# A change to a kernel

A Trainium2 kernel in Tile. Each change is traced through the code before it is run; then its result is given, and at the end why.

## The kernel

This version passes the check below.

~~~python
from contextlib import ExitStack
import concourse.bass as bass
import concourse.tile as tile
from concourse import mybir
from concourse._compat import with_exitstack
from concourse.masks import make_identity
F32 = mybir.dt.float32
BF16 = mybir.dt.bfloat16
I32 = mybir.dt.int32
AF = mybir.ActivationFunctionType
OP = mybir.AluOpType
AX = mybir.AxisListType
PE = mybir.EngineType.PE
P = 128
N = 3125
D = 128
E = 53125
NB = (N + P - 1) // P
NP = NB * P
TAIL = N - (NB - 1) * P
BANK = 512
BPB = BANK // P
NCH = (NB + BPB - 1) // BPB
EP = 125
EC = E // EP
NT = (E + NB * (P - 1)) // P
NT = (NT + 7) // 8 * 8
REC = 4
GRP = 8
RB = 2 * BANK
EPS = 1e-5
@with_exitstack
def gnn_kernel(ctx: ExitStack, tc: tile.TileContext, a: dict, out: bass.AP):
    nc = tc.nc
    R8 = a["L1_gnn_W"].shape[0]
    R16, NBASE = a["L2_gnn_comp"].shape
    NL = a["L0_gnn_W1"].shape[0]
    DE = a["edge_attr_32"].shape[1]
    const = ctx.enter_context(tc.tile_pool(name="const", bufs=1))
    dram = ctx.enter_context(tc.tile_pool(name="dram", bufs=1, space=bass.MemoryType.DRAM))
    psum = ctx.enter_context(tc.tile_pool(name="psum", bufs=1, space=bass.MemoryType.PSUM))
    PS = psum.tile([P, NCH, BANK], F32, name="PS")
    acc = PS.rearrange("p k c -> p (k c)")
    aux = psum.tile([P, BANK], F32, name="aux")
    slots = dram.tile([P * NT, REC], F32, name="slots")
    xtab = [dram.tile([NP, D], F32, name=f"xtab{l}") for l in range(NL)]
    t8 = dram.tile([NP * R8, D], F32, name="t8")
    t16 = dram.tile([NP * R16, D], F32, name="t16")
    g8 = dram.tile([NP * R8, D], F32, name="g8")
    ident = const.tile([P, P], F32, name="ident")
    make_identity(nc, ident)
    iota_row = const.tile([P, P], F32, name="iota_row")
    nc.gpsimd.iota(iota_row, pattern=[[1, P]], base=0, channel_multiplier=0,
                   allow_small_or_imprecise_dtypes=True)
    iota_p = const.tile([P, 1], F32, name="iota_p")
    nc.gpsimd.iota(iota_p, pattern=[[0, 1]], base=0, channel_multiplier=1,
                   allow_small_or_imprecise_dtypes=True)
    zeros = const.tile([P, BANK], F32, name="zeros")
    nc.vector.memset(zeros, 0.0)
    ones = const.tile([P, P], F32, name="ones")
    nc.vector.memset(ones, 1.0)
    eps = const.tile([P, 1], F32, name="eps")
    nc.vector.memset(eps, EPS)
    x_sb = const.tile([P, NB, D], F32, name="x_sb")
    xT = const.tile([P, NP], F32, name="xT")
    dl = const.tile([P, NT], F32, name="dl")
    srcI = const.tile([P, NT], I32, name="srcI")
    t8I = const.tile([P, NT], I32, name="t8I")
    t16I = const.tile([P, NT], I32, name="t16I")
    w_e = const.tile([P, NT], F32, name="w_e")
    r8 = const.tile([P, NT, R8], F32, name="r8")
    cinv = const.tile([P, NB * R8], F32, name="cinv")
    deg = const.tile([P, NB], F32, name="deg")
    boff = const.tile([1, 2, NT], I32, name="boff")
    def load(name, shape, src):
        t = const.tile(shape, src.dtype, name=name)
        nc.scalar.dma_start(t, src)
        return t
    def row(ap, n):
        return bass.AP(tensor=ap.tensor, offset=ap.offset, ap=[[0, P], [1, n]])
    with tc.tile_pool(name="bins", bufs=1) as bp:
        raw = {}
        for n_, eng in (("dst", nc.sync), ("src", nc.scalar), ("edge_type_8", nc.sync), ("edge_type_16", nc.scalar)):
            raw[n_] = bp.tile([EP, EC], I32, name=f"raw_{n_}")
            eng.dma_start(raw[n_], a[n_].rearrange("(p c) -> p c", p=EP))
        empty = bp.tile([P, NT, REC], F32, name="empty")
        nc.gpsimd.memset(empty, 0.0)
        nc.gpsimd.memset(empty[:, :, 1:2], -1.0)
        lanes = slots.rearrange("(p t) w -> p t w", p=P)
        nc.sync.dma_start(lanes, empty)
        nc.vector.memset(x_sb[:, NB - 1, :], 0.0)
        nc.sync.dma_start(x_sb[:, :NB - 1, :], a["x"][:(NB - 1) * P, :].rearrange("(b p) d -> p b d", p=P))
        nc.sync.dma_start(x_sb[:TAIL, NB - 1, :], a["x"][(NB - 1) * P:, :])
        meta = bp.tile([EP, EC, REC], F32, name="meta")
        blkI = bp.tile([EP, EC], I32, name="blkI")
        nc.vector.tensor_scalar(blkI, raw["dst"], 7, None, op0=OP.arith_shift_right)
        blk = bp.tile([EP, EC], F32, name="blk")
        nc.vector.tensor_copy(blk, blkI)
        dstf = bp.tile([EP, EC], F32, name="dstf")
        nc.vector.tensor_copy(dstf, raw["dst"])
        nc.vector.tensor_copy(meta[:, :, 0], raw["src"])
        nc.vector.scalar_tensor_tensor(meta[:, :, 1], blk, -float(P), dstf, op0=OP.mult, op1=OP.add)
        nc.vector.tensor_copy(meta[:, :, 2], raw["edge_type_8"])
        nc.vector.tensor_copy(meta[:, :, 3], raw["edge_type_16"])
        inb = bp.tile([EP, NB, EC], BF16, name="inb")
        nc.vector.tensor_tensor(inb, blk.unsqueeze(1).to_broadcast([EP, NB, EC]),
                                iota_row[:EP, :NB].unsqueeze(2).to_broadcast([EP, NB, EC]), OP.is_equal)
        rank = bp.tile([EP, NB, EC], F32, name="rank")
        for b in range(NB):
            nc.vector.tensor_tensor_scan(rank[:, b, :], inb[:, b, :], zeros[:EP, :EC], 0.0, OP.add, OP.add)
        cnt = bp.tile([EP, NB], F32, name="cnt")
        nc.vector.tensor_copy(cnt, rank[:, :, EC - 1])
        before = bp.tile([P, P], F32, name="before")
        nc.vector.tensor_scalar(before, iota_row, iota_p, None, op0=OP.is_gt)
        nc.tensor.matmul(PS[:EP, 0, :NB], before[:EP, :EP], cnt, start=True, stop=True)
        nc.tensor.matmul(PS[:, 1, :NB], ones[:EP, :], cnt, start=True, stop=True)
        padI = bp.tile([P, NB], I32, name="padI")
        nc.vector.tensor_scalar(padI, PS[:, 1, :NB], float(P - 1), None, op0=OP.add)
        ntI = bp.tile([P, NB], I32, name="ntI")
        nc.vector.tensor_scalar(ntI, padI, 7, None, op0=OP.arith_shift_right)
        ntf = bp.tile([P, NB], F32, name="ntf")
        nc.vector.tensor_copy(ntf, ntI)
        tend = bp.tile([P, NB], F32, name="tend")
        nc.vector.tensor_tensor_scan(tend, ntf, zeros[:, :NB], 0.0, OP.add, OP.add)
        base = bp.tile([P, NB], F32, name="base")
        nc.vector.tensor_sub(base, tend, ntf)
        nc.vector.tensor_scalar(base, base, float(P), -1.0, op0=OP.mult, op1=OP.add)
        nc.vector.tensor_add(base[:EP], base[:EP], PS[:EP, 0, :NB])
        nc.vector.tensor_tensor(rank, rank, base[:EP].unsqueeze(2).to_broadcast([EP, NB, EC]), OP.add)
        nc.vector.tensor_tensor(rank, rank, inb, OP.mult)
        pos = bp.tile([EP, EC], F32, name="pos")
        nc.vector.tensor_reduce(pos, rank.rearrange("p b c -> p c b"), AX.X, OP.add)
        posI = bp.tile([EP, EC], I32, name="posI")
        nc.vector.tensor_copy(posI, pos)
        tileI = bp.tile([EP, EC], I32, name="tileI")
        nc.vector.tensor_scalar(tileI, posI, 7, None, op0=OP.arith_shift_right)
        nc.vector.tensor_scalar(posI, posI, P - 1, None, op0=OP.bitwise_and)
        rowI = bp.tile([EP, EC], I32, name="rowI")
        nc.vector.scalar_tensor_tensor(rowI, posI, float(NT), tileI, op0=OP.mult, op1=OP.add)
        for c in range(EC):
            st = nc.gpsimd.indirect_dma_start(
                out=slots[:, :], out_offset=bass.IndirectOffsetOnAxis(ap=rowI[:, c:c + 1], axis=0),
                in_=meta[:, c, :], in_offset=None)
            tc.declare_no_dep(st.ins, group="scatter", reason="each edge has a slot of its own")
            tc.add_to_no_dep_group("scatter", st.ins)
        iota_t = bp.tile([1, NT], F32, name="iota_t")
        nc.gpsimd.iota(iota_t, pattern=[[1, NT]], base=0, channel_multiplier=0,
                       allow_small_or_imprecise_dtypes=True)
        tb = bp.tile([1, NT], F32, name="tb")
        nc.vector.memset(tb, 0.0)
        for b in range(NB - 1):
            nc.vector.scalar_tensor_tensor(tb, iota_t, tend[0:1, b:b + 1], tb, op0=OP.is_ge, op1=OP.add)
        nc.vector.tensor_scalar(boff[:, 0, :], tb, float(P), None, op0=OP.mult)
        nc.vector.tensor_scalar(boff[:, 1, :], tb, float(R8), None, op0=OP.mult)
        W1 = load("W1", [P, NL, D], a["L0_gnn_W1"].rearrange("l i o -> i l o"))
        W2 = load("W2", [P, NL, D], a["L0_gnn_W2"].rearrange("l i o -> i l o"))
        with nc.allow_non_contiguous_dma(reason="a few columns"):
            b1 = load("b1", [P, NL], a["L0_gnn_b1"].rearrange("l o -> o l"))
            compT = load("compT", [NBASE, R16], a["L2_gnn_comp"].rearrange("r b -> b r"))
        b2 = load("b2", [P, NL * D], row(a["L0_gnn_b2"], NL * D))
        rW = load("rW", [P, R8, D], a["L1_gnn_W"].rearrange("r i o -> i r o"))
        root = load("root", [P, D], a["L1_gnn_root"])
        rbias = load("rbias", [1, D], a["L1_gnn_bias"].rearrange("(a o) -> a o", a=1))
        aw1s = load("aw1s", [P, D], a["L2_gnn_attn_w1"][0:D, :])
        aw1d = load("aw1d", [P, D], a["L2_gnn_attn_w1"][D:2 * D, :])
        aw1e = load("aw1e", [2 * DE, D], a["L2_gnn_attn_w1"][2 * D:2 * D + 2 * DE, :])
        ab1 = load("ab1", [1, D], a["L2_gnn_attn_b1"].rearrange("(a o) -> a o", a=1))
        aw2 = load("aw2", [P, D], row(a["L2_gnn_attn_w2"], D))
        ab2 = load("ab2", [P, 1], row(a["L2_gnn_attn_b2"], 1))
        upd = load("upd", [P, D], a["L2_gnn_update"])
        gW = load("gW", [P, R8, D], a["L3_gnn_W"].rearrange("r i o -> i r o"))
        gbias = load("gbias", [P, R8 * D], row(a["L3_gnn_bias_term"], R8 * D))
        ggw = load("ggw", [P, R8 * D], row(a["L3_gnn_gate_weight"], R8 * D))
        ggb = load("ggb", [P, R8], row(a["L3_gnn_gate_bias"], R8))
        gloop = load("gloop", [P, D], a["L3_gnn_loop_weight"])
        esrc = load("esrc", [R16, 1], a["src"][0:R16].rearrange("(p o) -> p o", o=1))
        edst = load("edst", [R16, 1], a["dst"][0:R16].rearrange("(p o) -> p o", o=1))
        ea = const.tile([R16, 2 * DE], F32, name="ea")
        nc.scalar.dma_start(ea[:, :DE], a["edge_attr_32"][0:R16, :])
        nc.scalar.dma_start(ea[:, DE:], a["edge_attr_32_n2"][0:R16, :])
        m = bp.tile([P, NT, REC], F32, name="m")
        nc.sync.dma_start(m, lanes)
        nc.vector.tensor_copy(srcI, m[:, :, 0])
        nc.vector.tensor_copy(dl, m[:, :, 1])
        nc.vector.tensor_tensor(r8, m[:, :, 2].unsqueeze(2).to_broadcast([P, NT, R8]),
                                iota_row[:, :R8].unsqueeze(1).to_broadcast([P, NT, R8]), OP.is_equal)
        nc.vector.scalar_tensor_tensor(t8I, m[:, :, 0], float(R8), m[:, :, 2], op0=OP.mult, op1=OP.add)
        nc.vector.scalar_tensor_tensor(t16I, m[:, :, 0], float(R16), m[:, :, 3], op0=OP.mult, op1=OP.add)
    gat = ctx.enter_context(tc.tile_pool(name="gat", bufs=16))
    ohp = ctx.enter_context(tc.tile_pool(name="ohp", bufs=6))
    big = ctx.enter_context(tc.tile_pool(name="big", bufs=1))
    wk = ctx.enter_context(tc.tile_pool(name="wk", bufs=3))
    bases = ctx.enter_context(tc.tile_pool(name="bases", bufs=1))
    def blocks(j):
        b0 = j * BPB
        return b0, min(BPB, NB - b0)
    def chunk(j, nb):
        return PS[:, j, :nb * P].rearrange("p (k d) -> p k d", d=P)
    def by_block(table):
        return table.rearrange("(b p) d -> p b d", p=P)
    def offsets(t0, which, most):
        _, v = nc.values_load_multi_w_load_instructions(
            boff[0:1, which, t0:t0 + GRP], engines=[PE], min_val=0, max_val=most,
            skip_runtime_bounds_check_because="a count of at most NB - 1 blocks, times a constant")
        return v
    def gather(dst, table, idx):
        nc.gpsimd.indirect_dma_start(out=dst, out_offset=None, in_=table,
                                     in_offset=bass.IndirectOffsetOnAxis(ap=idx, axis=0))
    def aggregate(table, idx, weight=None, feature_major=False, beside=None):
        for t0 in range(0, NT, GRP):
            off = offsets(t0, 0, (NB - 1) * P)
            hots = []
            for t in range(t0, t0 + GRP):
                xg = gat.tile([P, D], F32, name="xg")
                gather(xg, table, idx[:, t:t + 1])
                oh = ohp.tile([P, P], F32, name="oh")
                if weight is None:
                    nc.vector.tensor_scalar(oh, iota_row, dl[:, t:t + 1], None, op0=OP.is_equal)
                else:
                    nc.vector.tensor_scalar(oh, iota_row, dl[:, t:t + 1], weight[:, t:t + 1], op0=OP.is_equal,
                                            op1=OP.mult)
                l, r = (xg, oh) if feature_major else (oh, xg)
                nc.tensor.matmul(acc[:, bass.ds(off[t - t0], P)], l, r, start=False, stop=t == NT - 1,
                                 skip_group_check=True)
                hots.append(oh)
            if beside is not None:
                beside(t0, hots)
    def count(t0, hots):
        off = offsets(t0, 1, (NB - 1) * R8)
        for t in range(t0, t0 + GRP):
            nc.tensor.matmul(aux[:, bass.ds(off[t - t0], R8)], hots[t - t0], r8[:, t, :], start=False,
                             stop=t == NT - 1, skip_group_check=True)
    def means(t0, hots):
        off = offsets(t0, 1, (NB - 1) * R8)
        w0 = 2 * P
        for u in range(t0, t0 + GRP, 2):
            for k in range(2):
                nc.tensor.transpose(aux[:, k * P:(k + 1) * P], dl[:, u + k:u + k + 1].to_broadcast([P, P]), ident)
            ohT = ohp.tile([P, 2, P], F32, name="ohT", bufs=3)
            nc.vector.tensor_scalar(ohT.rearrange("p k e -> p (k e)"), aux[:, :2 * P], iota_p, None, op0=OP.is_equal)
            for k in range(2):
                s = w0 + (u + k - t0) * R8
                nc.tensor.matmul(aux[:, s:s + R8], ohT[:, k, :], cinv[:, bass.ds(off[u + k - t0], R8)],
                                 start=True, stop=True)
        ws = wk.tile([P, GRP, R8], F32, name="ws")
        nc.vector.tensor_tensor(ws, aux[:, w0:w0 + GRP * R8].rearrange("p (t r) -> p t r", r=R8),
                                r8[:, t0:t0 + GRP, :], OP.mult)
        nc.vector.tensor_reduce(w_e[:, t0:t0 + GRP], ws, AX.X, OP.add)
    def layer_norm(r, dst, nb):
        s = wk.tile([P, BPB], F32, name="ln_s")
        nc.vector.tensor_reduce(s[:, :nb], r, AX.X, OP.add)
        nc.vector.tensor_scalar(s[:, :nb], s[:, :nb], 1.0 / D, None, op0=OP.mult)
        nc.vector.tensor_tensor(r, r, s[:, :nb].unsqueeze(2).to_broadcast([P, nb, D]), OP.subtract)
        sq = wk.tile([P, BPB, D], F32, name="ln_sq")
        nc.scalar.activation(sq[:, :nb, :], r, AF.Square)
        v = wk.tile([P, BPB], F32, name="ln_v")
        nc.vector.tensor_reduce(v[:, :nb], sq[:, :nb, :], AX.X, OP.add)
        nc.scalar.activation(v[:, :nb], v[:, :nb], AF.Sqrt, bias=eps, scale=1.0 / D)
        nc.vector.reciprocal(v[:, :nb], v[:, :nb])
        nc.vector.tensor_tensor(dst, r, v[:, :nb].unsqueeze(2).to_broadcast([P, nb, D]), OP.mult)
    def transpose_x(j):
        b0, nb = blocks(j)
        for k in range(nb):
            nc.tensor.transpose(PS[:, j, k * P:(k + 1) * P], x_sb[:, b0 + k, :], ident)
        nc.scalar.copy(xT[:, b0 * P:(b0 + nb) * P], PS[:, j, :nb * P])
    def residual(j):
        b0, nb = blocks(j)
        r = wk.tile([P, BPB, D], F32, name="res", bufs=4)
        nc.vector.scalar_tensor_tensor(r[:, :nb], chunk(j, nb), 0.0, x_sb[:, b0:b0 + nb, :], op0=OP.max, op1=OP.add)
        return r
    def relation_table(w, table, finish):
        wide = w.shape[1] * D
        wf = w.rearrange("p r o -> p (r o)")
        rows = table.rearrange("(n r) o -> n (r o)", r=w.shape[1])
        i = 0
        for b in range(NB):
            for c in range(0, wide, RB):
                k0 = i % 3 * 2
                for k in range(2):
                    nc.tensor.matmul(PS[:, k0 + k, :], xT[:, b * P:(b + 1) * P],
                                     wf[:, c + k * BANK:c + (k + 1) * BANK], start=True, stop=True)
                to = wk.tile([P, RB], F32, name="to", bufs=4)
                finish(to, PS[:, k0:k0 + 2, :].rearrange("p k c -> p (k c)"))
                (nc.sync if i % 2 else nc.scalar).dma_start(rows[b * P:(b + 1) * P, c:c + RB], to)
                i += 1
    def plain(to, ps):
        nc.scalar.copy(to[:, :BANK], ps[:, :BANK])
        nc.vector.tensor_copy(to[:, BANK:], ps[:, BANK:])
    wrel = const.tile([P, R16, D], F32, name="wrel")
    def relation_weights():
        oc = D // 8
        for o0 in range(0, D, oc):
            ws = bases.tile([NBASE, D, oc], F32, name="wsrc")
            nc.sync.dma_start(ws, a["L2_gnn_weight"][:, :, o0:o0 + oc])
            for o in range(oc):
                nc.tensor.matmul(aux[:, o * R16:(o + 1) * R16], ws[:, :, o], compT, start=True, stop=True)
            nc.vector.tensor_copy(wrel[:, :, o0:o0 + oc], aux[:, :oc * R16].rearrange("p (o r) -> p r o", r=R16))
    nc.tensor.matmul(aux[:, :NB * R8], zeros[:, :P], zeros[:, :NB * R8], start=True, stop=False,
                     skip_group_check=True)
    hT = big.tile([P, NP], F32, name="hT")
    yT = big.tile([P, NP], F32, name="yT")
    cur = x_sb
    for l in range(NL):
        for b in range(NB):
            nc.tensor.matmul(acc[:, b * P:(b + 1) * P], cur[:, b, :], ident, start=b % BPB == 0, stop=False,
                             skip_group_check=True)
        aggregate(a["x"] if l == 0 else xtab[l - 1][:, :], srcI, feature_major=True,
                  beside=(count, means, None)[min(l, 2)])
        if l == 0:
            counts = aux[:, :NB * R8]
            nc.vector.tensor_reduce(deg, counts.rearrange("p (b r) -> p b r", r=R8), AX.X, OP.add)
            nc.vector.tensor_scalar(cinv, counts, 1.0, None, op0=OP.max)
            nc.vector.reciprocal(cinv, cinv)
        if l == 1:
            relation_weights()
        new = big.tile([P, NB, D], F32, name="xl", bufs=2)
        for j in range(NCH):
            b0, nb = blocks(j)
            c = slice(b0 * P, (b0 + nb) * P)
            nc.vector.tensor_copy(hT[:, c], PS[:, j, :nb * P])
            nc.tensor.matmul(PS[:, j, :nb * P], W1[:, l, :], hT[:, c], start=True, stop=True)
            nc.scalar.activation(yT[:, c], PS[:, j, :nb * P], AF.Relu, bias=b1[:, l:l + 1])
            for k in range(nb):
                nc.tensor.matmul(PS[:, j, k * P:(k + 1) * P], yT[:, (b0 + k) * P:(b0 + k + 1) * P],
                                 W2[:, l, :], start=True, stop=True)
            nc.vector.tensor_tensor(new[:, b0:b0 + nb, :], chunk(j, nb),
                                    b2[:, l * D:(l + 1) * D].unsqueeze(1).to_broadcast([P, nb, D]), OP.add)
            if l < NL - 1:
                nc.sync.dma_start(by_block(xtab[l])[:, b0:b0 + nb, :], new[:, b0:b0 + nb, :])
            else:
                nc.vector.tensor_add(new[:, b0:b0 + nb, :], new[:, b0:b0 + nb, :], x_sb[:, b0:b0 + nb, :])
                layer_norm(new[:, b0:b0 + nb, :], x_sb[:, b0:b0 + nb, :], nb)
                transpose_x(j)
        cur = new
    relation_table(rW, t8, plain)
    for b in range(NB):
        o = acc[:, b * P:(b + 1) * P]
        nc.tensor.matmul(o, xT[:, b * P:(b + 1) * P], root, start=b % BPB == 0, stop=False, skip_group_check=True)
        nc.tensor.matmul(o, ones[0:1, :], rbias, start=False, stop=False, skip_group_check=True)
    aggregate(t8[:, :], t8I, w_e)
    for j in range(NCH):
        b0, nb = blocks(j)
        r = residual(j)
        layer_norm(r[:, :nb], x_sb[:, b0:b0 + nb, :], nb)
        nc.sync.dma_start(by_block(xtab[NL - 1])[:, b0:b0 + nb, :], x_sb[:, b0:b0 + nb, :])
        transpose_x(j)
    eaT = const.tile([2 * DE, R16], F32, name="eaT")
    nc.tensor.transpose(aux[:2 * DE, :R16], ea, ident[:R16, :R16])
    nc.vector.tensor_copy(eaT, aux[:2 * DE, :R16])
    ends = []
    for n_, idx in (("xs", esrc), ("xd", edst)):
        g = const.tile([R16, D], F32, name=n_)
        gather(g, xtab[NL - 1][:, :], idx)
        gT = const.tile([P, R16], F32, name=n_ + "T")
        nc.tensor.transpose(aux[:, :R16], g, ident[:R16, :R16])
        nc.vector.tensor_copy(gT, aux[:, :R16])
        ends.append(gT)
    nc.tensor.matmul(aux[:R16, :D], ends[0], aw1s, start=True, stop=False)
    nc.tensor.matmul(aux[:R16, :D], ends[1], aw1d, start=False, stop=False)
    nc.tensor.matmul(aux[:R16, :D], eaT, aw1e, start=False, stop=False)
    nc.tensor.matmul(aux[:R16, :D], ones[0:1, :R16], ab1, start=False, stop=True)
    eh = const.tile([R16, D], F32, name="eh")
    nc.vector.scalar_tensor_tensor(eh, aux[:R16, :D], 0.0, aw2[:R16, :], op0=OP.max, op1=OP.mult)
    alpha = const.tile([R16, 1], F32, name="alpha")
    nc.vector.tensor_reduce(alpha, eh, AX.X, OP.add)
    nc.scalar.activation(alpha, alpha, AF.Sigmoid, bias=ab2[:R16, :])
    nc.tensor.matmul(aux[:, :R16], alpha.to_broadcast([R16, P]), ident[:R16, :R16], start=True, stop=True)
    nc.vector.tensor_tensor(wrel, wrel, aux[:, :R16].unsqueeze(2).to_broadcast([P, R16, D]), OP.mult)
    u_sb = big.tile([P, NP], F32, name="hT")
    for j in range(NCH):
        b0, nb = blocks(j)
        for k in range(nb):
            nc.tensor.matmul(PS[:, j, k * D:(k + 1) * D], xT[:, (b0 + k) * P:(b0 + k + 1) * P], upd,
                             start=True, stop=True)
        nc.scalar.copy(u_sb[:, b0 * P:(b0 + nb) * P], PS[:, j, :nb * D])
    relation_table(wrel, t16, plain)
    for j in range(NCH):
        nc.tensor.matmul(PS[:, j, :], zeros[:, :P], zeros, start=True, stop=False, skip_group_check=True)
    aggregate(t16[:, :], t16I)
    for j in range(NCH):
        b0, nb = blocks(j)
        r = wk.tile([P, BPB, D], F32, name="res", bufs=4)
        for k in range(nb):
            nc.vector.scalar_tensor_tensor(r[:, k, :], u_sb[:, (b0 + k) * P:(b0 + k + 1) * P],
                                           deg[:, b0 + k:b0 + k + 1], PS[:, j, k * P:(k + 1) * P],
                                           op0=OP.mult, op1=OP.add)
        nc.vector.scalar_tensor_tensor(r[:, :nb], r[:, :nb], 0.0, x_sb[:, b0:b0 + nb, :], op0=OP.max, op1=OP.add)
        layer_norm(r[:, :nb], x_sb[:, b0:b0 + nb, :], nb)
        transpose_x(j)
    def gated(to, ps):
        nc.vector.tensor_tensor(to, ps, gbias, OP.add)
        pr = wk.tile([P, RB], F32, name="pr", bufs=2)
        nc.gpsimd.tensor_tensor(pr, to, ggw, OP.mult)
        s = wk.tile([P, R8], F32, name="gs")
        nc.vector.tensor_reduce(s, pr.rearrange("p (r o) -> p r o", r=R8), AX.X, OP.add)
        nc.vector.tensor_add(s, s, ggb)
        nc.scalar.activation(s, s, AF.Sigmoid)
        to3 = to.rearrange("p (r o) -> p r o", r=R8)
        nc.vector.tensor_tensor(to3, to3, s.unsqueeze(2).to_broadcast([P, R8, D]), OP.mult)
    relation_table(gW, g8, gated)
    for b in range(NB):
        nc.tensor.matmul(acc[:, b * P:(b + 1) * P], xT[:, b * P:(b + 1) * P], gloop, start=b % BPB == 0, stop=False,
                         skip_group_check=True)
    aggregate(g8[:, :], t8I)
    for j in range(NCH):
        b0, nb = blocks(j)
        r = residual(j)
        y = wk.tile([P, BPB, D], F32, name="y", bufs=2)
        layer_norm(r[:, :nb], y[:, :nb], nb)
        full = min(nb, NB - 1 - b0)
        if full:
            nc.sync.dma_start(out[b0 * P:(b0 + full) * P, :].rearrange("(b p) d -> p b d", p=P), y[:, :full])
        if full < nb:
            nc.sync.dma_start(out[(NB - 1) * P:, :], y[:TAIL, full])
_INS = ['x', 'src', 'dst', 'edge_attr_32', 'edge_attr_32_n2', 'edge_type_16', 'edge_type_8',
        'L0_gnn_W1', 'L0_gnn_b1', 'L0_gnn_W2', 'L0_gnn_b2', 'L1_gnn_W', 'L1_gnn_root', 'L1_gnn_bias',
        'L2_gnn_weight', 'L2_gnn_comp', 'L2_gnn_attn_w1', 'L2_gnn_attn_b1', 'L2_gnn_attn_w2', 'L2_gnn_attn_b2',
        'L2_gnn_update', 'L3_gnn_W', 'L3_gnn_bias_term', 'L3_gnn_gate_weight', 'L3_gnn_gate_bias',
        'L3_gnn_loop_weight']
def kernel(**inputs):
    import numpy as _np
    import concourse.bacc as _bacc
    from concourse.bass_utils import run_bass_kernel_spmd as _run
    nc = _bacc.Bacc("TRN2", target_bir_lowering=False, num_devices=1)
    arrays, args = {}, {}
    for name in _INS:
        v = _np.ascontiguousarray(inputs[name])
        arrays[f"in_{name}_dram"] = v
        args[name] = nc.dram_tensor(f"in_{name}_dram", v.shape, mybir.dt.from_np(v.dtype), kind="ExternalInput").ap()
    out = nc.dram_tensor("out_0_dram", (N, D), F32, kind="ExternalOutput").ap()
    with tile.TileContext(nc) as tc:
        gnn_kernel(tc, args, out)
    r = _run(nc, [arrays], core_ids=[0])
    return r.results[0]["out_0_dram"]
~~~

## The check

Each version is built for the chip and then run in the instruction-level simulator with its race detector on. The run must end, and the outputs must be finite and agree with the reference within bounds. A version can fail by a data race, a semaphore race, a deadlock, NaN or inf, wrong values, a read of memory that it has not written, or a refusal by the build. The simulator fills memory that was never written with NaN and refuses most reads of bytes that still belong to an earlier tile. Tile gives a tile its slot at its first write; tiles of one tag take their slots in the order in which the code first writes them, while other ready work may be reordered; a deadlock over slots is found when the kernel is built. The race detector takes semaphore waits and drains, with what follows from them, as order. Queue order serves between TensorE's matmuls and transposes, except in the row-tile case below; on another engine it does not order a compute instruction's write after an earlier compute instruction's read, whatever the distance. It also counts as data races, when nothing orders them, two engines on one PSUM bank and 32-partition quadrant, reads included; two matmuls from different row tiles of one tiling mode into one bank and quadrant; and two Pool instructions in which different Q7 cores both read or both write the same 16 partitions, the cores being counted from each operand's start partition. A wait on an engine's compute instruction covers its earlier compute instructions. Most reads of SBUF or PSUM bytes last written under another tensor's name are refused, padding included.

## Change 1, to the kernel above

~~~diff
--- before.py
+++ after.py
@@ -29,8 +29,18 @@
 GRP = 8
 RB = 2 * BANK
 EPS = 1e-5
+W = 16
+TE = (E + P - 1) // P
+FULL = TE - 1
+LASTN = E - FULL * P
+QR = TE // 4
+SBB = 3
+NSB = (NB + SBB - 1) // SBB
+SBN = SBB * P
+DRIFT = 44.0
+PADDST = 4095
 @with_exitstack
-def gnn_kernel(ctx: ExitStack, tc: tile.TileContext, a: dict, out: bass.AP):
+def any_order(ctx: ExitStack, tc: tile.TileContext, a: dict, out: bass.AP):
     nc = tc.nc
     R8 = a["L1_gnn_W"].shape[0]
     R16, NBASE = a["L2_gnn_comp"].shape
@@ -178,7 +188,7 @@
         ea = const.tile([R16, 2 * DE], F32, name="ea")
         nc.scalar.dma_start(ea[:, :DE], a["edge_attr_32"][0:R16, :])
         nc.scalar.dma_start(ea[:, DE:], a["edge_attr_32_n2"][0:R16, :])
-        m = bp.tile([P, NT, REC], F32, name="m")
+        m = bp.tile([P, NT, REC], F32, name="empty")
         nc.sync.dma_start(m, lanes)
         nc.vector.tensor_copy(srcI, m[:, :, 0])
         nc.vector.tensor_copy(dl, m[:, :, 1])
@@ -186,10 +196,10 @@
                                 iota_row[:, :R8].unsqueeze(1).to_broadcast([P, NT, R8]), OP.is_equal)
         nc.vector.scalar_tensor_tensor(t8I, m[:, :, 0], float(R8), m[:, :, 2], op0=OP.mult, op1=OP.add)
         nc.vector.scalar_tensor_tensor(t16I, m[:, :, 0], float(R16), m[:, :, 3], op0=OP.mult, op1=OP.add)
-    gat = ctx.enter_context(tc.tile_pool(name="gat", bufs=16))
+    gat = ctx.enter_context(tc.tile_pool(name="gat", bufs=8))
     ohp = ctx.enter_context(tc.tile_pool(name="ohp", bufs=6))
     big = ctx.enter_context(tc.tile_pool(name="big", bufs=1))
-    wk = ctx.enter_context(tc.tile_pool(name="wk", bufs=3))
+    wk = ctx.enter_context(tc.tile_pool(name="wk", bufs=2))
     bases = ctx.enter_context(tc.tile_pool(name="bases", bufs=1))
     def blocks(j):
         b0 = j * BPB
@@ -279,7 +289,7 @@
                 for k in range(2):
                     nc.tensor.matmul(PS[:, k0 + k, :], xT[:, b * P:(b + 1) * P],
                                      wf[:, c + k * BANK:c + (k + 1) * BANK], start=True, stop=True)
-                to = wk.tile([P, RB], F32, name="to", bufs=4)
+                to = wk.tile([P, RB], F32, name="to", bufs=2)
                 finish(to, PS[:, k0:k0 + 2, :].rearrange("p k c -> p (k c)"))
                 (nc.sync if i % 2 else nc.scalar).dma_start(rows[b * P:(b + 1) * P, c:c + RB], to)
                 i += 1
@@ -389,7 +399,7 @@
         transpose_x(j)
     def gated(to, ps):
         nc.vector.tensor_tensor(to, ps, gbias, OP.add)
-        pr = wk.tile([P, RB], F32, name="pr", bufs=2)
+        pr = wk.tile([P, RB], F32, name="pr", bufs=1)
         nc.gpsimd.tensor_tensor(pr, to, ggw, OP.mult)
         s = wk.tile([P, R8], F32, name="gs")
         nc.vector.tensor_reduce(s, pr.rearrange("p (r o) -> p r o", r=R8), AX.X, OP.add)
@@ -412,6 +422,400 @@
             nc.sync.dma_start(out[b0 * P:(b0 + full) * P, :].rearrange("(b p) d -> p b d", p=P), y[:, :full])
         if full < nb:
             nc.sync.dma_start(out[(NB - 1) * P:, :], y[:TAIL, full])
+@with_exitstack
+def in_order(ctx: ExitStack, tc: tile.TileContext, a: dict, out: bass.AP, pre: dict):
+    nc = tc.nc
+    R8 = a["L1_gnn_W"].shape[0]
+    R16, NBASE = a["L2_gnn_comp"].shape
+    NL = a["L0_gnn_W1"].shape[0]
+    DE = a["edge_attr_32"].shape[1]
+    GX = D + R8
+    const = ctx.enter_context(tc.tile_pool(name="f_const", bufs=1))
+    dram = ctx.enter_context(tc.tile_pool(name="f_dram", bufs=1, space=bass.MemoryType.DRAM))
+    psum = ctx.enter_context(tc.tile_pool(name="f_psum", bufs=1, space=bass.MemoryType.PSUM))
+    wk = ctx.enter_context(tc.tile_pool(name="f_wk", bufs=3))
+    gat = ctx.enter_context(tc.tile_pool(name="f_gat", bufs=24))
+    ohp = ctx.enter_context(tc.tile_pool(name="f_ohp", bufs=6))
+    xtab = [dram.tile([NP, D], F32, name=f"fx{l}") for l in range(NL + 1)]
+    gtab = dram.tile([NP, GX], F32, name="gtab")
+    ident, iota, ones = pre["ident"], pre["iota"], pre["ones"]
+    eps = const.tile([P, 1], F32, name="f_eps")
+    nc.vector.memset(eps, EPS)
+    def load(name, shape, src):
+        t = const.tile(shape, src.dtype, name="f_" + name)
+        nc.scalar.dma_start(t, src)
+        return t
+    def row(ap, n):
+        return bass.AP(tensor=ap.tensor, offset=ap.offset, ap=[[0, P], [1, n]])
+    W1 = load("W1", [P, NL, D], a["L0_gnn_W1"].rearrange("l i o -> i l o"))
+    W2 = load("W2", [P, NL, D], a["L0_gnn_W2"].rearrange("l i o -> i l o"))
+    with nc.allow_non_contiguous_dma(reason="a few columns"):
+        b1 = load("b1", [P, NL], a["L0_gnn_b1"].rearrange("l o -> o l"))
+        compT = load("compT", [NBASE, R16], a["L2_gnn_comp"].rearrange("r b -> b r"))
+    b2 = load("b2", [P, NL * D], row(a["L0_gnn_b2"], NL * D))
+    rW = load("rW", [P, R8, D], a["L1_gnn_W"].rearrange("r i o -> i r o"))
+    root = load("root", [P, D], a["L1_gnn_root"])
+    rbias = load("rbias", [1, D], a["L1_gnn_bias"].rearrange("(a o) -> a o", a=1))
+    aw1s = load("aw1s", [P, D], a["L2_gnn_attn_w1"][0:D, :])
+    aw1d = load("aw1d", [P, D], a["L2_gnn_attn_w1"][D:2 * D, :])
+    aw1e = load("aw1e", [2 * DE, D], a["L2_gnn_attn_w1"][2 * D:2 * D + 2 * DE, :])
+    ab1 = load("ab1", [1, D], a["L2_gnn_attn_b1"].rearrange("(a o) -> a o", a=1))
+    aw2 = load("aw2", [P, D], row(a["L2_gnn_attn_w2"], D))
+    ab2 = load("ab2", [P, 1], row(a["L2_gnn_attn_b2"], 1))
+    upd = load("upd", [P, D], a["L2_gnn_update"])
+    gW = load("gW", [P, R8, D], a["L3_gnn_W"].rearrange("r i o -> i r o"))
+    gb8 = load("gb8", [R8, D], a["L3_gnn_bias_term"])
+    ggb = load("ggb", [P, R8], row(a["L3_gnn_gate_bias"], R8))
+    gloop = load("gloop", [P, D], a["L3_gnn_loop_weight"])
+    esrc = load("esrc", [R16, 1], a["src"][0:R16].rearrange("(p o) -> p o", o=1))
+    edst = load("edst", [R16, 1], a["dst"][0:R16].rearrange("(p o) -> p o", o=1))
+    ea = const.tile([R16, 2 * DE], F32, name="f_ea")
+    nc.scalar.dma_start(ea[:, :DE], a["edge_attr_32"][0:R16, :])
+    nc.scalar.dma_start(ea[:, DE:], a["edge_attr_32_n2"][0:R16, :])
+    x_sb = const.tile([P, NB, D], F32, name="f_x")
+    nc.vector.memset(x_sb[:, NB - 1, :], 0.0)
+    nc.sync.dma_start(x_sb[:, :NB - 1, :], a["x"][:(NB - 1) * P, :].rearrange("(b p) d -> p b d", p=P))
+    nc.sync.dma_start(x_sb[:TAIL, NB - 1, :], a["x"][(NB - 1) * P:, :])
+    xT = const.tile([P, NP], F32, name="f_xT")
+    cnt = const.tile([R8, NP + W], F32, name="f_cnt")
+    gts = const.tile([P, NB, R8], F32, name="f_gts")
+    srcI = const.tile([P, TE], I32, name="f_srcI")
+    dlr = const.tile([P, TE], F32, name="f_dlr")
+    key8 = const.tile([P, TE], F32, name="f_key8")
+    key16 = const.tile([P, TE], F32, name="f_key16")
+    et8 = const.tile([P, TE], F32, name="f_et8")
+    offs = const.tile([1, TE], I32, name="f_offs")
+    shift = const.tile([1, NSB, TE], I32, name="f_shift")
+    with tc.tile_pool(name="f_pre", bufs=1) as pp:
+        f, lo = pre["f"], pre["lo"]
+        rel = pp.tile([QR, 4, P], F32, name="rel")
+        nc.vector.tensor_tensor(rel, f["dst"], f["dst"][:, :, 0:1].to_broadcast([QR, 4, P]), OP.subtract)
+        k8 = pp.tile([QR, 4, P], F32, name="k8")
+        nc.vector.scalar_tensor_tensor(k8, rel, float(R8), f["edge_type_8"], op0=OP.mult, op1=OP.add)
+        k16 = pp.tile([QR, 4, P], F32, name="k16")
+        nc.vector.scalar_tensor_tensor(k16, rel, float(R16), f["edge_type_16"], op0=OP.mult, op1=OP.add)
+        for n, (rows, dst) in enumerate(((f["src"], srcI), (rel, dlr), (k8, key8), (k16, key16),
+                                         (f["edge_type_8"], et8))):
+            ps = psum.tile([P, TE], F32, name="pw", bufs=3)
+            for k in range(4):
+                nc.tensor.transpose(ps[:, k * QR:(k + 1) * QR], rows[:, k, :], ident[:QR, :QR])
+            (nc.vector.tensor_copy if n % 2 == 0 else nc.scalar.copy)(dst, ps)
+        nc.vector.tensor_copy(offs, lo)
+    def shifts(nr):
+        for k in range(NSB):
+            sh = wk.tile([1, TE], F32, name="sh", bufs=2)
+            nc.vector.tensor_scalar(sh, pre["lo"], float(W - k * SBN), 0.0, op0=OP.add, op1=OP.max)
+            nc.vector.tensor_scalar(shift[:, k, :], sh, float(SBN + W), float(nr), op0=OP.min, op1=OP.mult)
+    def blocks(j):
+        b0 = j * BPB
+        return b0, min(BPB, NB - b0)
+    def values(rowap, most):
+        _, v = nc.values_load_multi_w_load_instructions(
+            rowap, engines=[mybir.EngineType.DVE], min_val=0, max_val=most,
+            skip_runtime_bounds_check_because="offsets are held between zero and the most by the arithmetic that makes them")
+        return v
+    def gather(dst, table, idx):
+        nc.gpsimd.indirect_dma_start(out=dst, out_offset=None, in_=table,
+                                     in_offset=bass.IndirectOffsetOnAxis(ap=idx, axis=0))
+    def one_hot(n, key, name, bufs=6):
+        oh = ohp.tile([P, n], F32, name=name, bufs=bufs)
+        nc.vector.tensor_scalar(oh, iota[:, :n], key, None, op0=OP.is_equal)
+        return oh
+    def last_tile(b):
+        return min(TE - 1, int((128.0 * (b + 1) + DRIFT) * E / (N * P)))
+    def first_tile(b):
+        return max(0, int((128.0 * b - DRIFT - W) * E / (N * P)))
+    def layer_norm(r, dst, nb):
+        s = wk.tile([P, BPB], F32, name="ln_s")
+        nc.vector.tensor_reduce(s[:, :nb], r, AX.X, OP.add)
+        nc.vector.tensor_scalar(s[:, :nb], s[:, :nb], 1.0 / D, None, op0=OP.mult)
+        nc.vector.tensor_tensor(r, r, s[:, :nb].unsqueeze(2).to_broadcast([P, nb, D]), OP.subtract)
+        v = wk.tile([P, BPB], F32, name="ln_v")
+        for k in range(nb):
+            sq = wk.tile([P, D], F32, name="ln_sq")
+            nc.scalar.activation(sq, r[:, k, :], AF.Square, accum_out=v[:, k:k + 1])
+        nc.scalar.activation(v[:, :nb], v[:, :nb], AF.Sqrt, bias=eps, scale=1.0 / D)
+        nc.vector.reciprocal(v[:, :nb], v[:, :nb])
+        nc.vector.tensor_tensor(dst, r, v[:, :nb].unsqueeze(2).to_broadcast([P, nb, D]), OP.mult)
+    def transpose_x(b):
+        pt = psum.tile([P, P], F32, name="pt", bufs=1)
+        nc.tensor.transpose(pt, x_sb[:, b, :], ident)
+        nc.scalar.copy(xT[:, b * P:(b + 1) * P], pt)
+    wrel = const.tile([P, R16, D], F32, name="f_wrel")
+    def relation_weights():
+        oc = D // 4
+        with tc.tile_pool(name="bases", bufs=1) as bases:
+            for o0 in range(0, D, oc):
+                ws = bases.tile([NBASE, D, oc], F32, name="wsrc")
+                nc.sync.dma_start(ws, a["L2_gnn_weight"][:, :, o0:o0 + oc])
+                pr = psum.tile([P, 2 * BANK], F32, name="pr", bufs=1)
+                for o in range(oc):
+                    nc.tensor.matmul(pr[:, o * R16:(o + 1) * R16], ws[:, :, o], compT, start=True, stop=True)
+                nc.vector.tensor_copy(wrel[:, :, o0:o0 + oc], pr[:, :oc * R16].rearrange("p (o r) -> p r o", r=R16))
+    relation_weights()
+    big_ctx = ExitStack()
+    big = big_ctx.enter_context(tc.tile_pool(name="f_gin", bufs=1))
+    for l in range(NL):
+        acc = big.tile([P, NP + W], F32, name="acc")
+        nc.vector.memset(acc, 0.0)
+        table = a["x"] if l == 0 else xtab[l - 1][:, :]
+        cur = x_sb if l == 0 else prev
+        nxt = big.tile([P, NB, D], F32, name="xl", bufs=2)
+        j = 0
+        for t in range(TE):
+            if t % GRP == 0:
+                off = values(offs[0:1, t:t + GRP], N - 1)
+            xg = gat.tile([P, GX], F32, name="xg")
+            gather(xg[:, :D], table, srcI[:, t:t + 1])
+            ps = psum.tile([P, TE], F32, name="pw", bufs=3)
+            nc.tensor.matmul(ps[:, :W], xg[:, :D], one_hot(W, dlr[:, t:t + 1], "ohw"), start=True, stop=True)
+            w = acc[:, bass.ds(off[t % GRP], W)]
+            nc.vector.tensor_tensor(w, ps[:, :W], w, OP.add)
+            while j < NCH and t == last_tile(min(NB, (j + 1) * BPB) - 1):
+                b0, nb = blocks(j)
+                c = slice(b0 * P, (b0 + nb) * P)
+                n = nb * P
+                pr = psum.tile([P, 2 * BANK], F32, name="pr", bufs=1)
+                for k in range(nb):
+                    nc.tensor.transpose(pr[:, k * P:(k + 1) * P], cur[:, b0 + k, :], ident)
+                hT = wk.tile([P, BANK], F32, name="hT", bufs=2)
+                nc.vector.tensor_tensor(hT[:, :n], pr[:, :n], acc[:, c], OP.add)
+                nc.tensor.matmul(pr[:, BANK:BANK + n], W1[:, l, :], hT[:, :n], start=True, stop=True)
+                yT = wk.tile([P, BANK], F32, name="yT", bufs=2)
+                nc.scalar.activation(yT[:, :n], pr[:, BANK:BANK + n], AF.Relu, bias=b1[:, l:l + 1])
+                for k in range(nb):
+                    nc.tensor.matmul(pr[:, k * P:(k + 1) * P], yT[:, k * P:(k + 1) * P], W2[:, l, :],
+                                     start=True, stop=True)
+                nc.vector.tensor_tensor(nxt[:, b0:b0 + nb, :], pr[:, :n].rearrange("p (k d) -> p k d", d=D),
+                                        b2[:, l * D:(l + 1) * D].unsqueeze(1).to_broadcast([P, nb, D]), OP.add)
+                if l == NL - 1:
+                    nc.vector.tensor_add(nxt[:, b0:b0 + nb, :], nxt[:, b0:b0 + nb, :], x_sb[:, b0:b0 + nb, :])
+                    layer_norm(nxt[:, b0:b0 + nb, :], x_sb[:, b0:b0 + nb, :], nb)
+                    for k in range(nb):
+                        transpose_x(b0 + k)
+                    nc.sync.dma_start(xtab[l].rearrange("(b p) d -> p b d", p=P)[:, b0:b0 + nb, :],
+                                      x_sb[:, b0:b0 + nb, :])
+                else:
+                    nc.sync.dma_start(xtab[l].rearrange("(b p) d -> p b d", p=P)[:, b0:b0 + nb, :],
+                                      nxt[:, b0:b0 + nb, :])
+                j += 1
+        prev = nxt
+    big_ctx.close()
+    big = ctx.enter_context(tc.tile_pool(name="f_sums", bufs=1))
+    def relational(table, width, nr, key, finish, gated=False, count=False):
+        shifts(nr)
+        sums = {}
+        nextk = 0
+        b = 0
+        for t in range(TE):
+            while nextk < NSB and t == first_tile(nextk * SBB):
+                s = big.tile([P, (SBN + 2 * W) * R16], F32, name="sums", bufs=2)
+                nc.vector.memset(s[:, :(SBN + 2 * W) * nr], 0.0)
+                sums[nextk] = s
+                nextk += 1
+            mine = [k for k in range(NSB) if first_tile(k * SBB) <= t <= last_tile(min(NB, (k + 1) * SBB) - 1)]
+            if t % GRP == 0:
+                group = range(t, min(t + GRP, TE))
+                of = {k: values(shift[0:1, k, t:t + len(group)], (SBN + W) * nr)
+                      for k in range(NSB) if any(first_tile(k * SBB) <= u <= last_tile(min(NB, (k + 1) * SBB) - 1) for u in group)}
+                if gated or count:
+                    oc = values(offs[0:1, t:t + len(group)], N - 1)
+            xg = gat.tile([P, GX], F32, name="xg")
+            gather(xg[:, :width], table, srcI[:, t:t + 1])
+            if gated:
+                rg = wk.tile([P, R8], F32, name="rg", bufs=4)
+                nc.vector.scalar_tensor_tensor(rg, iota[:, :R8], et8[:, t:t + 1], xg[:, D:GX],
+                                               op0=OP.is_equal, op1=OP.mult)
+                g = wk.tile([P, 1], F32, name="g", bufs=4)
+                nc.vector.tensor_reduce(g, rg, AX.X, OP.add)
+                oh = ohp.tile([P, W * nr], F32, name=f"oh{nr}")
+                nc.vector.tensor_scalar(oh, iota[:, :W * nr], key[:, t:t + 1], g, op0=OP.is_equal, op1=OP.mult)
+            else:
+                oh = one_hot(W * nr, key[:, t:t + 1], f"oh{nr}")
+            if count:
+                rg = one_hot(R8, et8[:, t:t + 1], "r8")
+            ps = psum.tile([P, TE], F32, name="pw", bufs=3)
+            nc.tensor.matmul(ps[:, :W * nr], xg[:, :D], oh, start=True, stop=True)
+            for k in mine:
+                w = sums[k][:, bass.ds(of[k][t % GRP], W * nr)]
+                nc.vector.tensor_tensor(w, ps[:, :W * nr], w, OP.add)
+            if gated or count:
+                pc = ps[:R8, 2 * P:2 * P + W]
+                nc.tensor.matmul(pc, rg, one_hot(W, dlr[:, t:t + 1], "ohw"), start=True, stop=True)
+                w = cnt[:, bass.ds(oc[t % GRP], W)]
+                nc.vector.tensor_tensor(w, pc, w, OP.add)
+            while b < NB and t == last_tile(b):
+                k = b // SBB
+                at = W + (b - k * SBB) * P
+                finish(b, sums[k][:, at * nr:(at + P) * nr].rearrange("p (d r) -> p r d", r=nr))
+                b += 1
+    def by_relation(b, s, w, nr, first):
+        pb = psum.tile([P, D], F32, name="pb", bufs=2)
+        first(pb)
+        for r in range(nr):
+            nc.tensor.matmul(pb, s[:, r, :], w[:, r, :], start=False, stop=r == nr - 1)
+        return pb
+    def residual(b, pb):
+        r = wk.tile([P, 1, D], F32, name="res", bufs=4)
+        nc.vector.scalar_tensor_tensor(r[:, 0, :], pb, 0.0, x_sb[:, b, :], op0=OP.max, op1=OP.add)
+        return r
+    sel = pre["sel"]
+    nc.vector.memset(cnt, 0.0)
+    def finish1(b, s):
+        blk = slice(b * P, (b + 1) * P)
+        ci = wk.tile([R8, P], F32, name="ci")
+        nc.vector.tensor_scalar(ci, cnt[:, blk], 1.0, None, op0=OP.max)
+        nc.vector.reciprocal(ci, ci)
+        pr = psum.tile([P, 2 * BANK], F32, name="pr", bufs=1)
+        for r in range(R8):
+            nc.tensor.matmul(pr[:, r * P:(r + 1) * P], sel[:, r, :], ci, start=True, stop=True)
+        sc = wk.tile([P, R8, P], F32, name="sc", bufs=1)
+        nc.vector.tensor_tensor(sc, s, pr.rearrange("p (r d) -> p r d", d=P), OP.mult)
+        def first(pb):
+            nc.tensor.matmul(pb, xT[:, blk], root, start=True, stop=False)
+            nc.tensor.matmul(pb, ones[0:1, :], rbias, start=False, stop=False)
+        r = residual(b, by_relation(b, sc, rW, R8, first))
+        layer_norm(r, x_sb[:, b:b + 1, :], 1)
+        transpose_x(b)
+        nc.sync.dma_start(xtab[NL][b * P:(b + 1) * P, :], x_sb[:, b, :])
+    relational(xtab[NL - 1][:, :], D, R8, key8, finish1, count=True)
+    eaT = const.tile([2 * DE, R16], F32, name="f_eaT")
+    pt = psum.tile([P, P], F32, name="pt", bufs=1)
+    nc.tensor.transpose(pt[:2 * DE, :R16], ea, ident[:R16, :R16])
+    nc.vector.tensor_copy(eaT, pt[:2 * DE, :R16])
+    ends = []
+    for n_, idx in (("xs", esrc), ("xd", edst)):
+        g = const.tile([R16, D], F32, name="f_" + n_)
+        gather(g, xtab[NL][:, :], idx)
+        gT = const.tile([P, R16], F32, name="f_" + n_ + "T")
+        pt = psum.tile([P, P], F32, name="pt", bufs=1)
+        nc.tensor.transpose(pt[:, :R16], g, ident[:R16, :R16])
+        nc.vector.tensor_copy(gT, pt[:, :R16])
+        ends.append(gT)
+    pb = psum.tile([P, D], F32, name="pb", bufs=2)
+    nc.tensor.matmul(pb[:R16, :D], ends[0], aw1s, start=True, stop=False)
+    nc.tensor.matmul(pb[:R16, :D], ends[1], aw1d, start=False, stop=False)
+    nc.tensor.matmul(pb[:R16, :D], eaT, aw1e, start=False, stop=False)
+    nc.tensor.matmul(pb[:R16, :D], ones[0:1, :R16], ab1, start=False, stop=True)
+    eh = const.tile([R16, D], F32, name="f_eh")
+    nc.vector.scalar_tensor_tensor(eh, pb[:R16, :D], 0.0, aw2[:R16, :], op0=OP.max, op1=OP.mult)
+    alpha = const.tile([R16, 1], F32, name="f_alpha")
+    nc.vector.tensor_reduce(alpha, eh, AX.X, OP.add)
+    nc.scalar.activation(alpha, alpha, AF.Sigmoid, bias=ab2[:R16, :])
+    pt = psum.tile([P, P], F32, name="pt", bufs=1)
+    nc.tensor.matmul(pt[:, :R16], alpha.to_broadcast([R16, P]), ident[:R16, :R16], start=True, stop=True)
+    nc.vector.tensor_tensor(wrel, wrel, pt[:, :R16].unsqueeze(2).to_broadcast([P, R16, D]), OP.mult)
+    V = const.tile([P, R8], F32, name="f_V")
+    gconst = const.tile([P, R8], F32, name="f_gconst")
+    for h in range(0, R8, BPB):
+        gbias = wk.tile([P, BANK], F32, name="hT", bufs=2)
+        nc.scalar.dma_start(gbias, row(a["L3_gnn_bias_term"][h:h + BPB], BANK))
+        ggw = wk.tile([P, BANK], F32, name="yT", bufs=2)
+        nc.scalar.dma_start(ggw, row(a["L3_gnn_gate_weight"][h:h + BPB], BANK))
+        nc.vector.tensor_tensor(gbias, gbias, ggw, OP.mult)
+        nc.vector.tensor_reduce(gconst[:, h:h + BPB], gbias.rearrange("p (r o) -> p r o", o=D), AX.X, OP.add)
+        nc.vector.tensor_tensor(ggw, gW[:, h:h + BPB, :].rearrange("p r o -> p (r o)"), ggw, OP.mult)
+        nc.vector.tensor_reduce(V[:, h:h + BPB], ggw.rearrange("p (r o) -> p r o", o=D), AX.X, OP.add)
+    nc.vector.tensor_add(gconst, gconst, ggb)
+    def finish2(b, s):
+        blk = slice(b * P, (b + 1) * P)
+        pd = psum.tile([P, P], F32, name="pt", bufs=1)
+        nc.tensor.matmul(pd, ones[:R8, :], cnt[:, blk], start=True, stop=True)
+        xd = wk.tile([P, P], F32, name="xd", bufs=2)
+        nc.vector.tensor_tensor(xd, xT[:, blk], pd, OP.mult)
+        r = residual(b, by_relation(b, s, wrel, R16, lambda pb: nc.tensor.matmul(pb, xd, upd, start=True, stop=False)))
+        layer_norm(r, x_sb[:, b:b + 1, :], 1)
+        transpose_x(b)
+        pg = psum.tile([P, P], F32, name="pt", bufs=1)
+        nc.tensor.matmul(pg[:, :R8], xT[:, blk], V, start=True, stop=True)
+        nc.vector.tensor_tensor(gts[:, b, :], pg[:, :R8], gconst, OP.add)
+        nc.scalar.activation(gts[:, b, :], gts[:, b, :], AF.Sigmoid)
+        rows = gtab[b * P:(b + 1) * P, :]
+        nc.sync.dma_start(rows[:, :D], x_sb[:, b, :])
+        nc.sync.dma_start(rows[:, D:GX], gts[:, b, :])
+    relational(xtab[NL][:, :], D, R16, key16, finish2)
+    nc.vector.memset(cnt, 0.0)
+    def finish3(b, s):
+        blk = slice(b * P, (b + 1) * P)
+        def first(pb):
+            nc.tensor.matmul(pb, xT[:, blk], gloop, start=True, stop=False)
+            nc.tensor.matmul(pb, cnt[:, blk], gb8, start=False, stop=False)
+        r = residual(b, by_relation(b, s, gW, R8, first))
+        y = wk.tile([P, 1, D], F32, name="y", bufs=2)
+        layer_norm(r, y, 1)
+        m = min(P, N - b * P)
+        nc.sync.dma_start(out[b * P:b * P + m, :], y[:m, 0, :])
+    relational(gtab[:, :], GX, R8, key8, finish3, gated=True)
+@with_exitstack
+def gnn_kernel(ctx: ExitStack, tc: tile.TileContext, a: dict, out: bass.AP):
+    nc = tc.nc
+    pp = ctx.enter_context(tc.tile_pool(name="pre", bufs=1))
+    R8 = a["L1_gnn_W"].shape[0]
+    keep = pp
+    lo = keep.tile([1, TE], F32, name="lo")
+    f = {}
+    with (tc.tile_pool(name="pre_psum", bufs=1, space=bass.MemoryType.PSUM) as psum,
+          tc.tile_pool(name="pre_tmp", bufs=1) as tmp):
+        ident = pp.tile([P, P], F32, name="p_ident")
+        make_identity(nc, ident)
+        iota = pp.tile([P, 2 * P], F32, name="p_iota")
+        nc.gpsimd.iota(iota, pattern=[[1, 2 * P]], base=0, channel_multiplier=0,
+                       allow_small_or_imprecise_dtypes=True)
+        ones = pp.tile([P, P], F32, name="p_ones")
+        nc.vector.memset(ones, 1.0)
+        sel = pp.tile([R8, R8, P], F32, name="p_sel")
+        nc.vector.tensor_copy(sel, ident[:R8, :R8].unsqueeze(2).to_broadcast([R8, R8, P]))
+        lohi = tmp.tile([1, 2, TE], I32, name="lohi")
+        for n, (name, pad) in enumerate((("dst", PADDST), ("src", 0), ("edge_type_8", 0), ("edge_type_16", 0))):
+            eng = (nc.sync, nc.scalar)[n % 2]
+            r = tmp.tile([QR, 4, P], I32, name="raw_" + name)
+            nc.vector.memset(r[96:QR, 3, :], pad)
+            e = a[name]
+            eng.dma_start(r[:, :3, :], e[:3 * QR * P].rearrange("(k q p) -> q k p", q=QR, p=P))
+            eng.dma_start(r[:QR - 1, 3, :], e[3 * QR * P:FULL * P].rearrange("(q p) -> q p", p=P))
+            eng.dma_start(r[QR - 1:QR, 3, :LASTN], e[FULL * P:].rearrange("(q p) -> q p", q=1))
+            f[name] = keep.tile([QR, 4, P], F32, name="f_" + name)
+            nc.vector.tensor_copy(f[name], r)
+        e = a["dst"]
+        with nc.allow_non_contiguous_dma(reason="the tiles' first and last destinations"):
+            firsts = bass.AP(tensor=e.tensor, offset=e.offset, ap=[[1, 1], [P, TE]])
+            lasts = bass.AP(tensor=e.tensor, offset=e.offset + P - 1, ap=[[1, 1], [P, FULL]])
+            nc.sync.dma_start(lohi[:, 0, :], firsts)
+            nc.scalar.dma_start(lohi[:, 1, :FULL], lasts)
+            nc.scalar.dma_start(lohi[:, 1, FULL:], e[E - 1:E].rearrange("(a o) -> a o", a=1))
+        hi = tmp.tile([1, TE], F32, name="hi")
+        nc.vector.tensor_copy(lo, lohi[:, 0, :])
+        nc.vector.tensor_copy(hi, lohi[:, 1, :])
+        bad = tmp.tile([1, 5, TE], F32, name="bad")
+        nc.vector.memset(bad, 0.0)
+        nc.vector.tensor_tensor(bad[:, 0, :FULL], hi[:, :FULL], lo[:, 1:], OP.is_gt)
+        span = tmp.tile([1, TE], F32, name="span")
+        nc.vector.tensor_sub(span, hi, lo)
+        nc.vector.tensor_scalar(bad[:, 1, :], span, float(W - 1), None, op0=OP.is_gt)
+        nc.vector.tensor_scalar(bad[:, 2, :FULL], span[:, :FULL], 1.0, None, op0=OP.is_lt)
+        drift = tmp.tile([1, TE], F32, name="drift")
+        nc.gpsimd.iota(drift, pattern=[[1, TE]], base=0, channel_multiplier=0,
+                       allow_small_or_imprecise_dtypes=True)
+        nc.vector.scalar_tensor_tensor(drift, drift, -float(N * P) / E, lo, op0=OP.mult, op1=OP.add)
+        nc.vector.tensor_scalar(bad[:, 3, :], drift, DRIFT, None, op0=OP.is_gt)
+        nc.vector.tensor_scalar(bad[:, 4, :], drift, -DRIFT, None, op0=OP.is_lt)
+        inner = tmp.tile([QR, 4, P - 1], F32, name="inner")
+        nc.vector.tensor_tensor(inner, f["dst"][:, :, :P - 1], f["dst"][:, :, 1:], OP.is_gt)
+        found = tmp.tile([QR, 1], F32, name="found")
+        nc.vector.tensor_reduce(found, inner, AX.XY, OP.add)
+        rows = tmp.tile([1, 1], F32, name="rows")
+        nc.vector.tensor_reduce(rows, bad, AX.XY, OP.add)
+        ps = psum.tile([1, 1], F32, name="ps_found")
+        nc.tensor.matmul(ps, ones[:QR, 0:1], found, start=True, stop=False)
+        nc.tensor.matmul(ps, ones[0:1, 0:1], rows, start=False, stop=True)
+        flag = keep.tile([1, 1], I32, name="flag")
+        nc.vector.tensor_scalar(flag, ps, 0.0, None, op0=OP.is_equal)
+    good = nc.values_load(flag[0:1, 0:1], min_val=0, max_val=1)
+    pre = {"ident": ident, "iota": iota, "ones": ones, "sel": sel, "f": f, "lo": lo}
+    with tc.If(good > 0) as cmp:
+        in_order(tc, a, out, pre)
+    with cmp.Else():
+        any_order(tc, a, out)
 _INS = ['x', 'src', 'dst', 'edge_attr_32', 'edge_attr_32_n2', 'edge_type_16', 'edge_type_8',
         'L0_gnn_W1', 'L0_gnn_b1', 'L0_gnn_W2', 'L0_gnn_b2', 'L1_gnn_W', 'L1_gnn_root', 'L1_gnn_bias',
         'L2_gnn_weight', 'L2_gnn_comp', 'L2_gnn_attn_w1', 'L2_gnn_attn_b1', 'L2_gnn_attn_w2', 'L2_gnn_attn_b2',
~~~

### Trace

1. Hunks in order.
 - Constants: W=16, TE=416, FULL=415, LASTN=5, QR=104, SBB=3, NSB=9, SBN=384, DRIFT, PADDST. The old kernel is renamed `any_order`.
 - `m` takes tag `empty` in `bins` (bufs=1). `gat` goes 16→8, `wk` 3→2, `to` 4→2, `pr` 2→1.
 - New `in_order`: PSUM tags `pw` (3), `pt` (1), `pr` (1, two banks), `pb` (2); SBUF pools `f_*`; DRAM `fx*`, `gtab`; DVE register offsets.
 - New `gnn_kernel`: pool `pre`, a test of `dst`, and `tc.If`/`Else`.

2. Does tag `empty` lose live data? `empty` is read only by `nc.sync.dma_start(lanes, empty)`. `m` is first written by `nc.sync.dma_start(m, lanes)`, after the scatters, so the one slot is free by then. Both tiles are [P,440,4] F32. Closed.

3. Can the smaller bufs block? Each `xg` in `any_order` is released by its own matmul. `to` is released by its DMA, and `pr` by the reduce in the same `gated`. `hots` holds eight `oh` on six slots, but `ohp` is not altered; the `count` matmul on `hots[0]` needs only `off`, `r8` and a PE turn, so it can run before the seventh `oh` is written. No cycle.

4. PSUM. `pre_psum` closes before the branches. `in_order`: `pw` 1664 B is one bank ×3, `pt` 1, `pr` 4096 B = 2, `pb` 2; total 8 banks. `any_order`: NCH=7 plus `aux` = 8, opened after `in_order` has closed its pools. It fits exactly.

5. SBUF is near the limit (about 208 KiB usable).
 - `pre`: lo 1664, ident 512, iota 1024, ones 512, sel 4096, f 8192, flag 32 = 16,032.
 - `any_order` const: up to boff 56,576; loads about 26,080 with NL=3; wrel 8192; late small tiles 1760; total 92,608.
 - `bins`: raw 6912, empty 7040, meta 6816, blkI/blk/dstf 5184, inb 21,280, rank 42,528, cnt/before/five small 1280, four position tiles 6912, iota_t/tb 3520 = 101,472.
 - Sum 210,112, which leaves about 2,700. NL is not printed; each further layer costs 1536, so NL=4 also fits.
 - Later phase: gat 4096, ohp 6144, big 51,200, wk about 29,312, bases 8192 = 98,944; below `bins`.
 - `in_order`: const about 92,672, wk 23,232, gat 24×544=13,056, ohp 9792, `sums` 2×26,624=53,248, plus 16,032 = 208,032, leaving about 4,800. `f_gin` (38,464) is closed before `f_sums`.
 It fits, with NL as the open quantity.

6. The pre-test. Is every read byte written? `memset(r[96:QR, 3, :], pad)` starts at partition 96. The DMAs fill k=0..2 for all rows, k=3 for 103 rows (415−312), and the last row's first 5 columns; its other 123 stay `pad`. `firsts` ends at 415·128=53120 < 53125; `lasts` ends at 127+414·128=53119, and `lohi[:,1,415]` takes E−1. `bad` is zeroed first. The `ps` matmuls accumulate K=104 and then K=1, both from row 0, into one [1,1]. `flag` is written on DVE before `values_load`. Closed.

7. Layout. Row (q,k) is tile k·104+q, and the transposes write `ps[:, k*QR:(k+1)*QR]`, so column t is tile t. `rel` subtracts the tile's first dst. Pad rel is at least 4095−3124=971, above W, and its keys lie above 128 and 256, so pads give zero one-hots of rel and of the keys; pad src 0 is a legal row.

8. GIN loop. t=0: `off` loads 8 values, the matmul writes [128,16] into `pw`, and DVE adds it into `acc[lo:lo+16]`. The largest end is 3124+16=3140 ≤ 3216. Chunk j=0 closes at last_tile(3)=int((512+44)/7.529)=73; later tiles have lo > 512 by the DRIFT test. j=5 ends at int(3116/7.529)=413, and j=6 at 415 with nb=1. All seven chunks are written, so `xtab[l]` is whole before the next gather. `tensor_tensor(w, ps, w)` has one PSUM input, one SBUF input and a start partition of 0; legal for VectorE.

9. Does `pr` mix groups? Transposes fill bank 0, hT reads it, W1 writes bank 1, and W2 rewrites bank 0 after hT. The Trainium skill's PSUM page says `first_mm` clears bits, not data, so single-shot start=True matmuls sharing a bank keep their neighbours. Tile orders two engines on one bank within a tensor. The same holds for `pc = ps[:R8, 2*P:2*P+W]`, columns 256–271 of 416 beside 0–255.

10. `relational`. Shift = clamp(lo+16−384k, 0, 400)·nr, and the window ends at most at 416·nr, where the memset of `sums` ends. Out-of-range windows land in the first or last 16 padding nodes, and blocks read from W on. k=0 opens at t=0; k=1 at int((384−60)/7.529)=43; k=2 at int(708/7.529)=94. k=0 ends at last_tile(2)=int(428/7.529)=56, before 94, so two slots suffice. Tile 415 closes b=24 with k=8. The nr=8 passes memset 3328 columns and touch no others.

11. DVE registers: one group needs at most 2 k's ×8 plus 8 for `oc`, 24 values, against 16 on PE earlier. The Trainium skill does not give the register count, so some doubt remains.

12. finish1: `sel[:, r, :]` with K=8 broadcasts 1/count over the features. finish2: ones[:8]ᵀ·cnt is the degree, still held since only `count`/`gated` passes touch `cnt`; x·deg·upd equals the old u·deg. finish3: the gate, made in finish2, is sigmoid(x·V+gconst), with V=ΣgW·ggw and gconst=Σbias·ggw+ggb; `cnt` then carries gate sums, and gb8 adds gate·bias. All match the old passes.

13. New reads. `xg[:, D:GX]` is read only in the gated pass, where width=GX. Every `gtab` row gets both its column parts. Blocks up to NP are written, with the x padding zeroed and `eps` in the root. `pt` at bufs=1: pd is read by xd before transpose_x, and pg follows; no hold crosses. `accum_out` columns fill v[:, :nb] before Sqrt.

14. Branch: `If ... as cmp` is followed directly by `cmp.Else()`. `out` is wholly written in either branch, and pools are closed at function ends. Whichever way dst is ordered, a valid path runs.

15. Weighing: no certain fault was found. The riskiest new access is the register-offset add into `sums`, closed by `op0=OP.min` at SBN+W. The remaining doubts are the SBUF margin with unprinted NL and the DVE register demand, both build refusals. The forecast is a pass.

Verdict before the run: it passes the check (chance of passing: 77 in 100).

### Result

The version passed the check. It also gave the right result on a Trainium2 chip.

## Why change 1 passed

A near version read memory that it had not written, or went out of bounds:

~~~text
RuntimeError: Attempt to read data for sbuf tensor sums_20546 (id: 3695) accessed memory that's potentially conflicting with
  - xl_14641 (line 563, id: 2615)
~~~

From that version to this one:

~~~diff
--- before.py
+++ after.py
@@ -611,5 +611,5 @@
             while nextk < NSB and t == first_tile(nextk * SBB):
                 s = big.tile([P, (SBN + 2 * W) * R16], F32, name="sums", bufs=2)
-                nc.vector.memset(s[:, W * nr:(W + SBN) * nr], 0.0)
+                nc.vector.memset(s[:, :(SBN + 2 * W) * nr], 0.0)
                 sums[nextk] = s
                 nextk += 1
~~~

The easiest place to break is the rim of `sums`. Each tile is added by `nc.vector.tensor_tensor(w, ps[:, :W * nr], w, OP.add)`, which reads `w` before writing it. `mine` admits tiles by the drift bound, not by their real destinations, so some windows fall in the W-node margins.

At nr=8, group k=1 opens at tile 43. On the mean slope lo there is about 324, so lo+16−384 is negative, the clamp gives 0, and columns 0–127 are read. At the high end the clamp gives 400·8=3200, and columns 3200–3327 are read.

`nc.vector.memset(s[:, :(SBN + 2 * W) * nr], 0.0)` writes all 3328 columns under the name `sums` first. The near version's `s[:, W * nr:(W + SBN) * nr]` covered only 128–3199. Its message names a read of `sums` over bytes of `xl`: `f_gin` was closed and `f_sums` opened on that space. Which margin was met first is likely the low one; the message gives no columns.

The rule comes from the check: most reads of bytes last written under another tensor's name are refused. `finish` reads only columns from W·nr up to at most (W+SBN)·nr, so margin values do not reach the output by the code; the near version on a chip is not run.

The trace in hindsight. The forecast was right. Step 10 decided it: windows may land in the rim, they end at 416·nr, and "The nr=8 passes memset 3328 columns and touch no others". Step 15 credits `OP.min` alone, which bounds the window but does not initialise it.

Step 5 is 64 B short in "wk about 29,312": the tags sum to 29,376, making that phase 99,008 rather than 98,944, still below `bins`. Step 12 is false in "only `count`/`gated` passes touch `cnt`": `finish2` reads it in the second pass, and two memsets write it. Step 9 is too wide in "beside 0–255": `pc` is written only in the nr=8 passes, where `ps[:, :W * nr]` is columns 0–127.

Step 5 assumed NL=3, which is not printed. Step 3 rested on a guess at scheduling. The successful build settles the space, register and slot-deadlock doubts.

To carry over. When a read-modify-write add uses a clamped runtime offset, check that the initial memset covers every column the clamp can reach, margins included, especially where the pool reuses a closed pool's bytes.
